# A change to a kernel

A Trainium2 kernel in raw Bass. Each change is traced through the code before it is run; then its result is given, and at the end why.

## The inputs

From the reference program:

~~~python
kernel_name = 'mk_adaln_d1_jaxref_r8_56bee1'
~~~

The reference program's inputs, by name, type and shape:

~~~text
L0_attn_x: float32 [1, 2048, 256]
L0_attn_q_w: float32 [256, 256]
L0_attn_k_w: float32 [256, 256]
L0_attn_v_w: float32 [256, 256]
L0_attn_g_w: float32 [256, 256]
L0_attn_out_w: float32 [256, 256]
L0_attn_fc1_w: float32 [256, 1024]
L0_attn_fc1_b: float32 [1024]
L0_attn_fc2_w: float32 [1024, 256]
L0_attn_fc2_b: float32 [256]
L0_attn_retn_norm_w: float32 [256]
L0_attn_final_norm_w: float32 [256]
L0_ffn_gate_w: float32 [16, 256]
L0_ffn_expert_gate_up: float32 [16, 352, 256]
L0_ffn_expert_down: float32 [16, 256, 176]
L0_ffn_shared_gate_up: float32 [1408, 256]
L0_ffn_shared_down: float32 [256, 704]
L0_ffn_shared_gate_vec: float32 [1, 256]
L0_c: float32 [1, 256]
L0_wmod: float32 [256, 1536]
~~~

## The kernel

This version passes the check below. Parts that the changes do not touch are left out, as marked.

~~~python
from contextlib import ExitStack
from dataclasses import dataclass
import numpy as np
import concourse.bass as bass
from concourse import mybir
F32 = mybir.dt.float32
F32R = mybir.dt.float32r
ALU = mybir.AluOpType
ACT = mybir.ActivationFunctionType
AX = mybir.AxisListType
P = 128
N = 2048
E = 256
KB = E // P
# ... lines 15 to 21 left out
NX = 16
NR = NX + 1
TOPK = 4
I = 176
IT = I - P
GU = 2 * I
SI = 704
SBLOCKS = 6
# ... lines 30 to 32 left out
ETILES = N * TOPK // P + NX
EUSED = ETILES - 1
ROW = E + 4
SPARE = N * TOPK
REGION = N + P
EMPTY = NX * REGION
G = 512
NG = N // G
TPG = G // P
# ... lines 42 to 44 left out
def shape_tables():
# ... lines 46 to 61 left out
    return {
        "t_trig": np.ascontiguousarray(trig.reshape(NT, P, 2, 2 * E)).astype(f32), "t_norm": tiled(norm),
        "t_causal": np.triu(np.ones((P, P), f32)), "t_smask": np.ascontiguousarray(state_mask).astype(f32),
        "t_parity": np.stack([1 - odd, odd], axis=1).astype(f32),
        "t_ident": np.eye(P, dtype=f32),
        "t_before": np.ascontiguousarray(np.broadcast_to(np.tril(np.ones((NX, NX), f32), -1)[None], (P, NX, NX))),
        "t_later": np.triu(np.ones((P, P), f32), 1),
        "t_route": np.ascontiguousarray(np.broadcast_to(np.concatenate([REGION * np.arange(NX, dtype=f32), P * np.arange(NX, dtype=f32),
                                                                        np.arange(ETILES, dtype=f32)])[None], (P, 2 * NX + ETILES))),
        "t_dest": ((np.arange(NT)[None, None, :] * P + s[:, None, None]) * TOPK + np.arange(TOPK)[None, :, None]).astype(np.int32),
# ... lines 72 to 74 left out
def per(count, t):
    return t * count + count
# ... lines 77 to 95 left out
def build(nc, io, out):
    ctx = ExitStack()
    dram = {n: nc.dram_tensor(n, shape, F32, kind="Internal").ap() for n, shape in (
        ("dispatched", (EMPTY + NX * P, ROW)), ("results", (N * TOPK + (4 + NX) * P, E)), ("x3_rows", (N, E)), ("x4_rows", (N, E)))}
    with ctx:
        scopes = [ctx]
        home = {}
        def sb(name, shape, dt=F32, side="left"):
            size = 4 * int(np.prod(shape[1:]))
            tensor = scopes[-1].enter_context(nc.sbuf_tensor(name, shape, dt, side=side))
            home[name] = nc.sbuf_base - size if side == "left" else nc.sbuf_top
            return tensor
        phase_sems = []
        def sem(name):
            phase_sems.append(nc.alloc_semaphore(name))
# ... lines 111 to 117 left out
        def wait(eng, s, value):
            if isinstance(value, int) and value <= 0:
                return
            eng.wait_ge(s, value)
# ... lines 122 to 125 left out
        weights = sb("weights", [P, TOPK, NT])
# ... lines 127 to 129 left out
        s_down = nc.alloc_semaphore("down_in")
        late = ctx.enter_context(ExitStack())
        with ExitStack() as routed:
            with ExitStack() as attended:
                scopes.append(attended)
# ... lines 135 to 143 left out
                def at(name, shape, dt=F32):
                    offset = place[0]
                    place[0] = offset + 4 * int(np.prod(shape[1:])) + 31 & ~31
                    return nc.alloc_sbuf_tensor_at(name, shape, dt, offset=offset)
# ... lines 148 to 150 left out
                scopes.append(late)
                rows = sb("rows", [P, NT, ROW], side="right")
                scopes.pop()
                scopes.append(routed)
# ... lines 155 to 163 left out
                forward = mlp(nc, io, sem, wait, alone, bank, ident, neghalf, modb, h_all, x2T, wf1, wf2, act1, a1, near, early, h3T,
                              rows, logits, order, chosen, before_tile, ebefore, wsg, dram, s_filled, retention.done)
                with nc.Block() as block:
                    @block.sync
                    def _(sp):
                        retention.sync(sp, forward)
                        forward.sync(sp)
                    @block.gpsimd
                    def _(pool):
                        retention.gpsimd(pool, forward)
                        forward.gpsimd(pool)
                    @block.scalar
                    def _(act):
                        retention.scalar(act, forward)
                        forward.scalar(act)
                    @block.vector
                    def _(dve):
                        retention.vector(dve, forward)
                        forward.vector(dve)
                    @block.tensor
                    def _(pe):
                        retention.tensor(pe, forward)
                        forward.tensor(pe)
                release_sems()
                scopes.pop()
            scopes.append(routed)
            place = [home["modb"]]
            def put(name, shape, dt=F32):
                home[name] = place[0] + 31 & ~31
                place[0] = home[name] + 4 * int(np.prod(shape[1:]))
                return nc.alloc_sbuf_tensor_at(name, shape, dt, offset=home[name])
            wgu = [put("wgu_hi", [P, KB, NX, GU], F32R)]
            assert place[0] >= home["x2T_hi"]
            last = forward.rows(NT - TPG)
            shared = shared_and_dispatch(nc, io, put, sem, wait, alone, bank, gb, weights, tile_expert, tile_row, h3T, rows, logits,
# ... lines 199 to 204 stand in the diff
            with nc.Block() as block:
                @block.sync
                def _(sp):
                    shared.sync(sp)
                    experts.sync(sp)
                @block.gpsimd
                def _(pool):
                    shared.gpsimd(pool)
                    experts.gpsimd(pool)
                @block.scalar
                def _(act):
                    shared.scalar(act)
                    experts.scalar(act)
                @block.vector
                def _(dve):
                    shared.vector(dve)
                    experts.vector(dve)
                @block.tensor
                def _(pe):
                    shared.tensor(pe)
                    experts.tensor(pe)
def attention(nc, io, sb, sem, wait, alone, bank, ident, neghalf, eps, modb, gb, h_all, x2T, wf1, wf2, wmod, w2_32):
    norm = sb("norm", [P, NT, H])
    causal = sb("causal", [P, P])
    parity = sb("parity", [P, 2])
    smask = sb("smask", [P, H, DH + 1])
    trig = sb("trig", [P, 2, 2, 2 * E])
    rw, fw = sb("rw", [P, KB]), sb("fw", [P, KB])
    rwk = sb("rwk", [P, KB])
    ccol, scol = sb("ccol", [P, KB]), sb("scol", [P, KB])
    sign = sb("sign", [P, E])
    rot1, rot2 = sb("rot1", [P, 2 * E]), sb("rot2", [P, 2 * E])
    probs = sb("probs", [P, H, P])
    wq32 = probs[:, :, :].rearrange("p (k n) s -> p k (n s)", k=KB)
# ... lines 239 to 265 left out
    names = """rwk wq_in0 wq_in1 fw_in wo_in w1_in w2_in wq_hi wq_lo wo_hi wo_lo w1_hi w1_lo w2_ga w2_hi w2_lo eps tables vecs wmod_in0 wmod_in1 wmod_in2 x_in0 x_in1 trig_in0 trig_in1
        silu_c mod_ps mod_sb sgn gates prep
        st6 mv ve rstd h1 h ssq mse rms hr hT_ps hT_hi hT_lo qk_ps vg_ps rope qk v sg qkT_ps qT kT sc_ps m0 m1 m2 m3 inter o_ps st_ps state
        oT oTT_ps rabs den den2 osq og oms omse orms y yT_ps yT_hi yT_lo out_ps x2 ssq2 mse2 rms2 x2r x2T_ps x2_hi x2_lo""".split()
    S = {n: sem("s_" + n) for n in names}
# ... lines 271 to 317 left out
    QKVG = [(k, cols, scale) for k in range(KB) for cols, scale in ((slice(0, E), rw), (slice(E, 2 * E), rwk), (slice(2 * E, 4 * E), rw))]
    def scalar(act, mlp):
        def load_table(dst, name):
            act.dma_start(dst[tuple([slice(None)] * len(dst.shape))], io[name]).then_inc(S["tables"], 16)
# ... lines 322 to 453 left out
    def gpsimd(pool, mlp):
# ... lines 455 to 463 left out
        def add_eps(src, ready, tmp, name, t):
            pool.wait_ge(S[ready], per(1, t))
            nc.gpsimd.tensor_tensor(tmp, src, eps[:, 0:1], ALU.add).then_inc(S[name], 1)
        def inverse_root(src, ready, dst, name, t, reader):
            pool.wait_ge(S[ready], per(1, t))
            wait(pool, S[reader], per(1, t - 2))
            nc.gpsimd.tensor_tensor(dst, src, neghalf[:, 0:1], ALU.pow).then_inc(S[name], 1)
# ... lines 471 to 532 left out
    def vector(dve, mlp):
        count = {}
        def step(name, ins):
            count[name] = count.get(name, 0) + 1
            ins.then_inc(S[name], 1)
            dve.wait_ge(S[name], count[name])
        dve.wait_ge(S["vecs"], 32)
        nc.vector.tensor_scalar(rwk[:, :], rw[:, :], float(DH) ** -0.5, None, ALU.mult).then_inc(S["rwk"], 1)
        def low_projections(k):
            for n in range(3 * k, 3 * k + 3):
                _, cols, scale = QKVG[n]
# ... lines 544 to 701 left out
        mlp.ahead.split(0)
# ... lines 703 to 708 left out
        mlp.ahead.split(1)
        of(split_x2T, NT - 3)
        of(residual, NT - 2)
        mlp.ahead.split(2)
        mlp.ahead.split(3)
        of(split_yT, NT - 1)
        of(split_x2T, NT - 2)
        mlp.ahead.split(4)
        of(residual, NT - 1)
        mlp.ahead.split(5)
        mlp.ahead.split(6)
        of(split_x2T, NT - 1)
        mlp.ahead.split(7)
    def tensor(pe, mlp):
# ... lines 723 to 734 left out
        def product3(dst, lhs, rhs, start, stop):
            nc.tensor.matmul(dst, lhs[0], rhs[0], start=start, stop=False)
            nc.tensor.matmul(dst, lhs[0], rhs[1], start=False, stop=False)
            return nc.tensor.matmul(dst, lhs[1], rhs[0], start=False, stop=stop)
# ... lines 739 to 877 left out
class Ahead:
# ... lines 879 to 885 left out
    split: object = None
    first_product: object = None
    second_product: object = None
def mlp(nc, io, sem, wait, alone, bank, ident, neghalf, modb, h_all, x2T, wf1, wf2, act1, a1, near, early, h3T,
# ... lines 890 to 892 left out
    h3 = early[:, 0:TPG * E].rearrange("p (t e) -> p t e", e=E)
    versus = early[:, TPG * E:(TPG + 2) * E].rearrange("p (t e x) -> p t e x", t=2, x=NX)
    STAGE = 10
    stage = rows[:, STAGE:NT, :].rearrange("p t c -> p (t c)")[:, 0:2 * KB * GU].rearrange("p (c k n) -> p c k n", c=2, k=KB)
    names = """st_in0 st_in1 w_hi w_lo zeros spare_in fill gab xb b1in b2in wr_in x_in0 x_in1 x_in2 x_in3 res1 res f_ps act a_hi a_lo fc2 x3
        st6 mv ve rstd xn h3 tr_ps h32 hi lo lg_ps lg versus ahead order chosen start before
        x3_out row_out0 row_out1 row_out2 row_out3 tab_in""".split()
    S = {n: sem("m_" + n) for n in names}
# ... lines 901 to 907 left out
    SCH = 2 * SI // GU
# ... lines 909 to 911 left out
    def chunk(n):
        cols = slice(n * GU, n * GU + GU)
        return stage[:, n % 2, :, :], [w[:, :, cols] for w in wsg]
    def sync(sp):
# ... lines 916 to 918 left out
        def load_shared(n):
            wait(sp, S["w_lo"], n - 1)
            sp.dma_start(stage[:, n % 2, :, :], io["shared_gu"].rearrange("(k p) n -> p k n", p=P)[:, :, n * GU:n * GU + GU]).then_inc(S[f"st_in{n % 2}"], 16)
# ... lines 922 to 933 left out
        sp.dma_start(ebefore[:, :, :], io["t_before"]).then_inc(S["tab_in"], 16)
# ... lines 935 to 940 left out
        for g in range(2, NG):
# ... lines 942 to 946 left out
        sp.wait_ge(S["x3_out"], 16 * (NT - TPG))
        for i in range(TPG):
            sp.wait_ge(S[f"row_out{i}"], 16 * (NG - 1))
# ... lines 950 to 977 left out
    def gpsimd(pool):
        for g in range(1, NG):
# ... lines 980 to 987 left out
    def gelu(g, b):
# ... lines 989 to 994 left out
        wait(act, S["a_lo"], n - 1)
        nc.scalar.activation(act1[:, b % 2, :], hidden[b % 2][:, :], ACT.Gelu_apprx_tanh, bias=b1[:, b:b + 1]).then_inc(S["act"], 1)
        act.wait_ge(S["act"], n + 1)
        wait(act, S["fc2"], n - 3)
        nc.scalar.copy(a1[0][:, b % RING, :], act1[:, b % 2, :]).then_inc(S["a_hi"], 1)
    ahead.gelu = lambda b: gelu(0, b)
    def scalar(act):
        for g in range(1, NG):
            for b in range(FB):
                gelu(g, b)
                if g == 1 and b < SCH:
                    st, dst = chunk(b)
                    act.wait_ge(S[f"st_in{b % 2}"], (b // 2 + 1) * 16)
                    nc.scalar.copy(dst[0], st).then_inc(S["w_hi"], 1)
                if b >= TAIL:
                    R.evacuate(g - 1, b - TAIL)
    def split(g, b):
        dve, n = nc.vector, g * FB + b
        dve.wait_ge(S["a_hi"], n + 1)
        nc.vector.tensor_tensor(a1[1][:, b % RING, :], act1[:, b % 2, :], a1[0][:, b % RING, :].bitcast(F32), ALU.subtract).then_inc(S["a_lo"], 1)
    ahead.split = lambda b: split(0, b)
    def vector(dve):
# ... lines 1017 to 1019 left out
        for g in range(1, NG):
            for b in range(FB):
                if g == 1 and 0 < b <= SCH:
                    st, dst = chunk(b - 1)
                    dve.wait_ge(S["w_hi"], b)
                    nc.vector.tensor_tensor(dst[1], st, dst[0].bitcast(F32), ALU.subtract).then_inc(S["w_lo"], 1)
# ... lines 1026 to 1028 left out
                split(g, b)
# ... lines 1030 to 1038 left out
                if g == 1 and b == FB - 3:
                    dve.wait_ge(S["tab_in"], 16)
# ... lines 1041 to 1063 left out
    def second_product(g, b):
        pe, n = nc.tensor, g * FB + b
        pe.wait_ge(S["a_lo"], n + 1)
# ... lines 1067 to 1074 left out
        for i in range(TPG):
            dst = outs[g % 2][i // 2][:, (i % 2) * E:(i % 2) * E + E]
            cols = slice(i * P, i * P + P)
            for j, (an, wn) in enumerate(((0, 0), (0, 1), (1, 0))):
                mm = nc.tensor.matmul(dst, a1[an][:, b % RING, cols], wf2[wn][:, b, :],
                                      start=(b == 0 and j == 0 and i % 2 == 0), stop=(b == FB - 1 and j == 2), skip_group_check=True)
        mm.then_inc(S["fc2"], 1)
    ahead.first_product, ahead.second_product = lambda b: first_product(0, b), lambda b: second_product(0, b)
    def tensor(pe):
        for g in range(1, NG):
# ... lines 1085 to 1100 left out
        for b in range(FB - SKEW, FB):
            second_product(NG - 1, b)
        R.route(NG - 2, TPG - 1)
# ... lines 1104 to 1107 left out
ROW_STEPS = """x3 st6 mv ve rstd xn h3 tr_ps h32 hi lo lg_ps lg versus ahead order chosen before x3_out row_out0 row_out1 row_out2 row_out3""".split()
# ... lines 1109 to 1124 left out
def normalised_rows(nc, sem, wait, alone, neghalf, ident, modb, h_all, near, early, h3T, rows, logits, order, chosen, before_tile,
                    ebefore, x3_tiles, outs, b_tr, b_lg, first, S):
    b1, b2, wr, xt, res, (st6, mv, ve, rstd), xn, hT32, fill, spare = near
    h3 = early[:, 0:TPG * E].rearrange("p (t e) -> p t e", e=E)
    versus = early[:, TPG * E:(TPG + 2) * E].rearrange("p (t e x) -> p t e x", t=2, x=NX)
    sp, pool, act, dve, pe = nc.sync, nc.gpsimd, nc.scalar, nc.vector, nc.tensor
    later = first > 0
    S = S if S else {n: sem("n_" + n) for n in ROW_STEPS}
# ... lines 1133 to 1136 left out
    def store(t, i):
        sp.wait_ge(S["x3"], upto(t))
        sp.dma_start(x3_tiles[t, :, :], h_all[:, t, :]).then_inc(S["x3_out"], 16)
        sp.wait_ge(S["h3"], upto(t))
        sp.dma_start(rows[:, t, 0:E], h3[:, i, :]).then_inc(S[f"row_out{i}"], 16)
# ... lines 1142 to 1153 left out
    def add_residual(g, i):
        t = g * TPG + i
        if not later:
            dve.wait_ge(S["fc2"], per(FB, g))
# ... lines 1158 to 1169 left out
    def centre(g, i):
        t, p = g * TPG + i, i % 2
        wait(dve, S["h3"], upto(t - 2))
        nc.vector.scalar_tensor_tensor(xn[:, p, :], h_all[:, t, :], mv[:, p, 0:1], modb[:, 4, :], ALU.subtract, ALU.mult).then_inc(S["xn"], 1)
    def modulate(g, i):
# ... lines 1175 to 1178 left out
        wait(dve, S[f"row_out{i}"], (g - first // TPG) * 16)
        nc.vector.scalar_tensor_tensor(h3[:, i, :], xn[:, p, :], rstd[:, p, :], modb[:, 3, :], ALU.mult, ALU.add).then_inc(S["h3"], 1)
# ... lines 1181 to 1197 left out
                                       versus[:, :, :, :], ALU.mult, ALU.is_lt).then_inc(S["ahead"], 1)
    def choose(g, h):
        t, u = g * TPG + 2 * h, g * 2 + h - pair0
        two = slice(t, t + 2)
        dve.wait_ge(S["ahead"], u + 1)
        nc.vector.tensor_reduce(order[:, two, :], versus[:, :, :, :], AX.X, ALU.add).then_inc(S["order"], 1)
        dve.wait_ge(S["order"], u + 1)
        nc.vector.tensor_scalar(chosen[:, two, :], order[:, two, :], TOPK - 0.5, None, ALU.is_lt).then_inc(S["chosen"], 1)
        dve.wait_ge(S["chosen"], u + 1)
        for n in range(2):
            wait(dve, S["before"], 2 * u + n)
            nc.vector.tensor_tensor(before_tile[:, t + n + 1, :], before_tile[:, t + n, :], chosen[:, t + n, :], ALU.add).then_inc(S["before"], 1)
    def transpose_h3(g, i):
        t = g * TPG + i
        pe.wait_ge(S["h3"], upto(t))
        wait(pe, S["h32"], upto(t - 1))
        for k in range(KB):
            tr = nc.tensor.transpose(b_tr[:, k * P:k * P + P], h3[:, i, k * P:k * P + P], ident[:, :])
        tr.then_inc(S["tr_ps"], 1)
    def route(g, i):
        t, p = g * TPG + i, i % 2
        pe.wait_ge(S["h32"], upto(t))
        wait(pe, S["lg"], t - kept)
        for k in range(KB):
            mm = nc.tensor.matmul(b_lg[:, 0:NR], hT32[:, p, k, :], wr[:, k, :], start=(k == 0), stop=(k == KB - 1))
        mm.then_inc(S["lg_ps"], 1)
    return Rows(S, store, inverse_std, evacuate, add_residual, stats, centre, modulate, low_part, keep_logits, compare, choose, transpose_h3, route)
def shared_and_dispatch(nc, io, sb, sem, wait, alone, bank, gb, weights, tile_expert, tile_row, h3T, rows, logits,
                        order, chosen, before_tile, ebefore, wsg, wgu, dram, s_filled, s_down, home, last):
    INT = mybir.dt.int32
    NB, LAST = SBLOCKS, SBLOCKS - 1
    bank = [bank[n] for n in (0, 3, 5, 7, 1, 4, 2, 6)]
    LG = NG - 1
    RING, SKEW = 3, 2
# ... lines 1232 to 1238 stand in the diff
    later, ones = sh[:, 0, 0:P], sh[:, 0, P:2 * P]
    table = sb("table", [P, 2 * NX + ETILES])
    region, steps, tile_no = table[:, 0:NX], table[:, NX:2 * NX], table[:, 2 * NX:2 * NX + ETILES]
    dest, unfilled = sb("dest", [P, TOPK, NT], INT), sb("unfilled", [P, NX], INT)
    best = sb("best", [P, NT])
    pick, slot = sb("pick", [P, NT, NX]), sb("slot", [P, TOPK, NT], INT)
    early_slots = nc.alloc_sbuf_tensor_at("early_slots", [P, EARLY, NX], F32, offset=home["fill"])
    late_slots, slot32, ez = ebefore[:, EARLY:NT, :], weights, chosen
    counted, used, end, gain = sb("counted", [NX, 1]), sb("used", [NX, 1]), sb("end", [NX, 1]), sb("gain", [NX, 2])
# ... lines 1248 to 1254 stand in the diff
    gate_b, up_b, b_rank, b_count = bank[0:2], bank[2:4], bank[6], bank[7]
    outs = [bank[4:6], bank[6:8]]
    NCHUNKS = 3
    x3_tiles = dram["x3_rows"].rearrange("(t p) e -> t p e", p=P)
    x4_tiles = dram["x4_rows"].rearrange("(t p) e -> t p e", p=P)
    def groups(body):
        for g in range(NG):
            body(g, g % 2)
# ... lines 1263 to 1269 stand in the diff
        count = [[0] * 6, [1] * 6, [2, 1, 2, 1, 2, 1], [2, 1, 2, 1, 2, 1]]
        start = NCHUNKS + sum(map(sum, count[:g])) + sum(count[g][:b])
        return range(start, start + count[g][b])
# ... lines 1273 to 1296 stand in the diff
        def store_x4(g, i):
# ... lines 1298 to 1330 stand in the diff
            sp.wait_ge(s_sent[t], 16 * TOPK)
    def store_last(sp):
        for i in range(TPG):
            sp.wait_ge(S["x4"], NT - TPG + i + 1)
            sp.dma_start(x4_tiles[NT - TPG + i, :, :], x4[:, i, :]).then_inc(S[f"x4_out{i}"], 16)
    def gpsimd(pool):
        nc.gpsimd.memset(rows[:, :, E:ROW], 0.0).then_inc(S["pad"], 1)
        nc.gpsimd.memset(ones[:, :], 1.0).then_inc(S["ones"], 1)
        nc.gpsimd.memset(gain[:, 0:1], 1.0).then_inc(S["gain"], 1)
        pool.wait_ge(S["pad"], 1)
        pool.wait_ge(s_filled, 16 * (NX // 4))
        def low_down(n):
            _, st, dst = chunk(n)
            pool.wait_ge(S["w_hi"], n + 1)
            nc.gpsimd.tensor_tensor(dst[1], st, dst[0].bitcast(F32), ALU.subtract).then_inc(S["wd_lo"], 1)
        PACE = 4
        sent = [0]
        def number(k, tiles):
            for t in tiles:
                wait(pool, s_sent[t], 16 * k)
            cols = slice(tiles[0], tiles[-1] + 1)
            nc.gpsimd.tensor_copy(rows[:, cols, E:E + 1].bitcast(INT), dest[:, k, cols].unsqueeze(2)).then_inc(S["col"], 1)
        def send(k, tiles, numbered, ready):
            pool.wait_ge(S["col"], numbered)
            pool.wait_ge(S["slots"], ready)
            for t in tiles:
                if sent[0] % PACE == 0:
                    pool.wait_ge(S["g_ps"], sent[0] // PACE + 1)
                sent[0] += 1
                pool.indirect_dma_start(out=dram["dispatched"], out_offset=bass.IndirectOffsetOnAxis(ap=slot[:, k, t:t + 1], axis=0),
                                        in_=rows[:, t, :], in_offset=None).then_inc(s_sent[t], 16)
        near, far = range(0, EARLY // 2), range(EARLY // 2, EARLY)
        near2, far2 = range(EARLY, EARLY + 3), range(EARLY + 3, NT)
        last.inverse_std(LG, 0)
        last.inverse_std(LG, 1)
        pool.wait_ge(S["tab_in"], 64)
        number(0, near)
        number(0, far)
        low_down(0)
        last.inverse_std(LG, 2)
        last.inverse_std(LG, 3)
        low_down(1)
        send(0, near, 1, 1)
        low_down(2)
        send(0, far, 2, 1)
        for k in range(1, TOPK):
            number(k, near)
            send(k, near, 2 * k + 1, k + 1)
            number(k, far)
            send(k, far, 2 * k + 2, k + 1)
        for i in range(TPG):
            pool.wait_ge(last.S[f"row_out{i}"], 16)
        done = 2 * TOPK
        number(0, near2)
        number(0, far2)
        send(0, near2, done + 1, TOPK + 1)
        send(0, far2, done + 2, TOPK + 1)
        for k in range(1, TOPK):
            number(k, near2)
            send(k, near2, done + 2 * k + 1, TOPK + k + 1)
            number(k, far2)
            send(k, far2, done + 2 * k + 2, TOPK + k + 1)
# ... lines 1393 to 1400 stand in the diff
            nc.scalar.activation(ez[:, :, :], ez[:, :, :], ACT.Exp).then_inc(S["exps"], 1)
# ... lines 1402 to 1408 stand in the diff
            wait(act, S["a_lo"], n - 1)
            nc.scalar.activation(hid[P - m:P, b % 2, :], gate_b[b % 2][0:m, :], ACT.Silu).then_inc(S["act"], 1)
        def high(g, b):
            n, m = g * NB + b, P if b < LAST else HROWS
            act.wait_ge(S["hid"], n + 1)
            wait(act, S["fc2"], n - 2)
            nc.scalar.copy(a1[0][0:m, b % RING, :], hid[0:m, b % 2, :]).then_inc(S["a_hi"], 1)
        silu(0, 0)
        high_down(0)
        last.evacuate(LG, 0)
        high(0, 0)
        silu(0, 1)
        last.evacuate(LG, 1)
        high_down(1)
        last.evacuate(LG, 2)
        high(0, 1)
        silu(0, 2)
        last.evacuate(LG, 3)
        high(0, 2)
        high_down(2)
        def body(g, q):
            for b in range(3 if g == 0 else 0, NB):
                silu(g, b)
# ... lines 1432 to 1444 stand in the diff
            dve.wait_ge(S["w_hi"], n + 1)
            nc.vector.tensor_tensor(dst[1], st, dst[0].bitcast(F32), ALU.subtract).then_inc(S["w_lo"], 1)
        done = [0]
        def chain(ins):
            done[0] += 1
            ins.then_inc(S["chain"], 1)
            dve.wait_ge(S["chain"], done[0])
        def flat(x):
            return x[:, :, :].rearrange("p t e -> p (t e)")
        def rank_early():
            dve.wait_ge(S["tab_in"], 64)
            dve.wait_ge(S["rank_ps"], 1)
            ranked = b_rank[:, 0:EARLY * NX].rearrange("p (t e) -> p t e", e=NX)
            nc.vector.tensor_tensor(early_slots[:, :, :], ranked, region.unsqueeze(1).broadcast_to([P, EARLY, NX]), ALU.add).then_inc(S["first"], 1)
            dve.wait_ge(S["first"], 1)
        def rank_late():
            dve.wait_ge(S["rank_ps"], 2)
            ranked = b_rank[:, 0:(NT - EARLY) * NX].rearrange("p (t e) -> p t e", e=NX)
            chain(nc.vector.tensor_tensor(late_slots, ranked, region.unsqueeze(1).broadcast_to([P, NT - EARLY, NX]), ALU.add))
        def slots(k, late):
            tiles = slice(EARLY, NT) if late else slice(0, EARLY)
            chain(nc.vector.scalar_tensor_tensor(pick[:, tiles, :], order[:, tiles, :], float(k), late_slots if late else early_slots[:, :, :],
                                                 ALU.is_equal, ALU.mult))
            chain(nc.vector.tensor_reduce(slot32[:, k, tiles], pick[:, tiles, :], AX.X, ALU.add))
            nc.vector.tensor_copy(slot[:, k, tiles], slot32[:, k, tiles]).then_inc(S["slots"], 1)
        def tiles_of_experts():
            dve.wait_ge(S["count_ps"], 1)
            nc.vector.tensor_tensor(first_free[:, :], b_count[0:1, NX:2 * NX], region[0:1, :], ALU.add).then_inc(S["free"], 1)
            chain(nc.vector.tensor_copy(counted[:, :], b_count[0:NX, 0:1]))
            chain(nc.vector.tensor_scalar(above, steps[0:NX, :], counted[:, 0:1], None, ALU.is_lt))
            chain(nc.vector.tensor_reduce(used[:, :], above, AX.X, ALU.add))
            nc.vector.tensor_scalar(gain[:, 1:2], used[:, :], -float(P), float(REGION), ALU.mult, ALU.add).then_inc(S["gain"], 1)
        def ends_of_experts():
            dve.wait_ge(S["base_ps"], 1)
# ... lines 1479 to 1491 left out
        def weigh(k):
            chain(nc.vector.scalar_tensor_tensor(flat(pick), flat(order), float(k), flat(ez), ALU.is_equal, ALU.mult))
            chain(nc.vector.tensor_reduce(weights[:, k, :], pick[:, :, :], AX.X, ALU.add))
        def share():
            chain(nc.vector.tensor_reduce(wsum[:, :], weights[:, :, :].rearrange("p k t -> p t k"), AX.X, ALU.add))
            chain(nc.vector.reciprocal(wrec[:, :], wsum[:, :]))
            nc.vector.tensor_tensor(weights[:, :, :], weights[:, :, :], wrec[:, :].unsqueeze(1).broadcast_to([P, TOPK, NT]), ALU.mult).then_inc(S["weighed"], 1)
        def product(g, b):
            n = g * NB + b
            dve.wait_ge(S["act"], n + 1)
            if b < LAST:
                dve.wait_ge(S["u_ps"], g * LAST + b + 1)
                nc.vector.tensor_tensor(hid[:, b % 2, :], hid[:, b % 2, :], up_b[b % 2][:, :], ALU.mult).then_inc(S["hid"], 1)
            else:
                nc.vector.tensor_tensor(hid[0:HROWS, b % 2, :], hid[HROWS:P, b % 2, :], gate_b[b % 2][HROWS:P, :], ALU.mult).then_inc(S["hid"], 1)
        def low_hidden(g, b):
            n = g * NB + b
            dve.wait_ge(S["a_hi"], n + 1)
            wait(dve, S["fc2"], n - 2)
            if b < LAST:
                nc.vector.tensor_tensor(a1[1][:, b % RING, :], hid[:, b % 2, :], a1[0][:, b % RING, :].bitcast(F32), ALU.subtract).then_inc(S["a_lo"], 1)
            else:
                nc.vector.tensor_tensor(a1[0][HROWS:P, b % RING, :], hid[0:HROWS, b % 2, :], a1[0][0:HROWS, b % RING, :].bitcast(F32),
                                        ALU.subtract).then_inc(S["a_lo"], 1)
        def add_shared(g, i, q):
            t, p = g * TPG + i, i % 2
            dve.wait_ge(S["fc2"], per(NB, g))
            wait(dve, S["x4"], per(1, t - 2))
            nc.vector.scalar_tensor_tensor(sh[:, p, :], outs[q][i // 2][:, (i % 2) * E:(i % 2) * E + E], sgate[:, bass.ds(t, 1)],
                                           gb[:, :], ALU.mult, ALU.mult).then_inc(S["sh"], 1)
            dve.wait_ge(S["sh"], per(1, t))
            dve.wait_ge(S[f"x_in{i}"], g * 16 + 16)
            nc.vector.tensor_tensor(x4[:, i, :], sh[:, p, :], x4[:, i, :], ALU.add).then_inc(S["x4"], 1)
# ... lines 1525 to 1527 left out
        def first_blocks():
# ... lines 1529 to 1538 left out
            slots(0, False)
# ... lines 1540 to 1554 left out
            slots(1, False)
            last.compare(LG, 0)
            hidden(0, 2)
            last.low_part(LG, 2)
            last.keep_logits(LG, 2)
            last.choose(LG, 0)
            slots(2, False)
            last.low_part(LG, 3)
            last.keep_logits(LG, 3)
            last.compare(LG, 1)
            last.choose(LG, 1)
        def route(g, b):
            if g == 0 and b == 3:
                tiles_of_experts()
                slots(3, False)
                rank_late()
                slots(0, True)
            elif g == 0 and b == 4:
                ends_of_experts()
                less_best()
                slots(1, True)
            elif g == 0:
                slots(2, True)
            elif g == 1 and b == 0:
                experts_of_tiles()
                shared_gate()
                slots(3, True)
            elif g == 1 and b < 5:
                weigh(b - 1)
            elif g == 1:
                share()
        def body(g, q):
            if g == 0:
                first_blocks()
            for b in range(3 if g == 0 else 0, NB):
                if b == SKEW and g > 0:
                    for i in range(TPG):
# ... lines 1592 to 1602 stand in the diff
            add_shared(NG - 1, i, (NG - 1) % 2)
    def tensor(pe):
        def ranks(tiles):
            width = len(tiles) * NX
            cols = slice(tiles[0], tiles[-1] + 1)
            nc.tensor.matmul(b_rank[:, 0:width], ones[:, :], before_tile[:, cols, :], start=True, stop=False)
            nc.tensor.matmul(b_rank[:, 0:width], later[:, :], chosen[:, cols, :], start=False, stop=True).then_inc(S["rank_ps"], 1)
        def early_ranks():
            pe.wait_ge(S["ones"], 1)
            pe.wait_ge(S["tab_in"], 64)
            ranks(range(EARLY))
        def count():
            pe.wait_ge(last.S["before"], 2 + TPG)
            nc.tensor.matmul(b_count[0:NX, 0:1], before_tile[:, NT, :], ones[:, 0:1], start=True, stop=True)
            nc.tensor.matmul(b_count[0:1, NX:2 * NX], ones[:, 0:1], before_tile[:, NT, :], start=True, stop=True).then_inc(S["count_ps"], 1)
            ranks(range(EARLY, NT))
        def base_of_experts():
            pe.wait_ge(S["gain"], 2)
            pe.wait_ge(S["free"], 1)
            nc.tensor.matmul(b_count[0:NX, 0:1], later[0:NX, 0:NX], used[:, :], start=True, stop=True).then_inc(S["base_ps"], 1)
        def tiles_of_experts():
            pe.wait_ge(S["gain"], 3)
            nc.tensor.matmul(b_count[0:1, 0:ETILES], gain[:, 0:1], passed, start=True, stop=True)
            nc.tensor.matmul(b_count[0:1, ETILES:2 * ETILES], gain[:, 1:2], passed, start=True, stop=True).then_inc(S["tiles_ps"], 1)
        def first_product(g, b):
            n = g * NB + b
            cols = bass.ds(g * G, G)
            for part, dst, done in ((0, gate_b, "g_ps"), (SFULL * P, up_b, "u_ps")):
                if b == LAST and done == "u_ps":
                    continue
                start = part + b * P if b < LAST else 2 * SFULL * P
                wait(pe, S["act" if done == "g_ps" and b != 1 else "hid"], n - 1)
                for k in range(KB):
                    for i, (wn, xn_) in enumerate(((0, 0), (0, 1), (1, 0))):
                        mm = nc.tensor.matmul(dst[b % 2][:, :], wsg[wn][:, k, start:start + P], h3T[xn_][:, k, cols],
                                              start=(k == 0 and i == 0), stop=(k == KB - 1 and i == 2))
                mm.then_inc(S[done], 1)
        def second_product(g, b, q):
            n = g * NB + b
            if isinstance(g, int) and g == 0:
                pe.wait_ge(S["wd_lo"], b // 2 + 1)
            pe.wait_ge(S["a_lo"], n + 1)
            if g == 0 and b == 0:
                pe.wait_ge(last.S["x3"], TPG)
            if b == 0:
                wait(pe, S["sh"], (g - 1) * TPG)
                if isinstance(g, int) and g == 1:
                    pe.wait_ge(S["tiles"], 2)
            for i in range(TPG):
                dst = outs[q][i // 2][:, (i % 2) * E:(i % 2) * E + E]
                for an, wn, m in ((0, 0, P), (0, 1, P), (1, 0, P)) if b < LAST else ((0, 0, P), (0, 1, HROWS)):
                    mm = nc.tensor.matmul(dst, a1[an][0:m, b % RING, i * P:i * P + P], wsd[wn][0:m, b, :],
                                          start=(b == 0 and an + wn == 0 and i % 2 == 0), stop=(b == LAST and wn == 1), skip_group_check=True)
            mm.then_inc(S["fc2"], 1)
# ... lines 1657 to 1674 left out
        count()
# ... lines 1676 to 1678 left out
        def body(g, q):
            for b in range(NB if g else 0):
                first_product(g, b)
                if g == 1 and b == 0:
                    tiles_of_experts()
                if b >= SKEW:
                    second_product(g, b - SKEW, q)
                else:
                    second_product(g - 1, NB - SKEW + b, 1 - q)
        groups(body)
        for b in range(NB - SKEW, NB):
            second_product(NG - 1, b, (NG - 1) % 2)
    done = dict(S, store_last=store_last, wda=wda, pieces=NX + NX // 2)
    return Stage(sync, gpsimd, scalar, vector, tensor, done)
def experts_and_combine(nc, io, sem, wait, alone, bank, ident, gb, weights, tile_expert, tile_row, wgu, rows, dram, s_down, out, home, before):
    INT = mybir.dt.int32
    bank = [bank[n] for n in (0, 3, 5, 7, 1, 4, 2, 6)]
    XR, YR = 16, 4
    TROWS = P // 2
    place = [0]
    def at(name, shape, dt=F32):
        offset = place[0] + 31 & ~31
        place[0] = offset + 4 * int(np.prod(shape[1:]))
        return nc.alloc_sbuf_tensor_at(name, shape, dt, offset=offset)
    wda = before["wda"]
    place[0] = home["wsg_lo"]
    xe = [at(f"xe{r}", [P, ROW]) for r in range(XR)]
    xT = [at(f"xT_{n}", [P, 2, KB, P], F32R) for n in ("hi", "lo")]
    place[0] = home["hid"]
    wdt = at("wdt", [P, NX, E], F32R)
    place[0] = home["ebefore"]
    sg, hx = at("e_sg", [P, 2, I]), at("hx", [P, 2, 2 * P])
    place[0] = home["wsd_hi"]
    hT = [at(f"e_hT_{n}", [P, 4, 2 * P], F32R) for n in ("hi", "lo")]
    yb = at("yb", [P, YR, E])
    names = "x4_in w_hi w_lo zero xT_ps x_hi x_lo gu_ps sg hx hT_ps h_hi h_lo y_ps y".split()
    S = {n: sem("e_" + n) for n in names}
    s_in = [sem(f"e_in{r}") for r in range(XR)]
    s_sent = [sem(f"e_sent{r}") for r in range(YR)]
# ... lines 1718 to 1724 stand in the diff
    res = dram["results"][0:N * TOPK, :].rearrange("(t p k) e -> t p k e", k=TOPK, p=P)
    out_tiles = out.rearrange("a (t p) e -> (a t) p e", p=P)
    t_bank, gu_bank, hT_bank, y_bank = bank[0:2], bank[2:4], bank[4:6], bank[6:8]
    dispatched = dram["dispatched"]
    NCH = 4
    LAG = 4
    def chunk(n):
        c = slice(4 * n, 4 * n + 4)
        return rows[:, c, 0:E], wdt[:, c, :]
    def sent_in_all(r):
        return (EUSED - r + YR - 1) // YR * 16
    def sent(j, r):
        return (j - r % YR) * (16 // YR) + 16
    def pipeline(eng, body):
        for t in range(XR):
            body(t, t % XR, lambda lag, t=t: t - lag >= 0)
        whole = EUSED // XR * XR
        with eng.Fori(1, EUSED // XR) as j:
            for r in range(XR):
                body(j * XR + r, r, lambda lag: True)
        for t in range(whole, EUSED + LAG):
            body(t, t % XR, lambda lag, t=t: t - lag < EUSED)
    def sync(sp):
        sp.wait_ge(before["g_ps"], SBLOCKS * NG)
        sp.wait_ge(before["tiles"], 2)
        def body(j, r, live):
            if live(0):
                wait(sp, s_sent[r % YR], sent(j - XR, r))
                row = sp.value_load(tile_row[0:1, bass.ds(j, 1)], min_val=0, max_val=EMPTY + (NX - 1) * P)
                sp.dma_start(xe[r][:, 0:E + 1], dispatched[bass.ds(row, P), 0:E + 1]).then_inc(s_in[r], 16)
            if isinstance(j, int) and j == 3:
                sp.dma_start(rows[:, :, 0:E], io["expert_rest"]).then_inc(s_down, 16)
            if isinstance(j, int) and j == 7:
                before["store_last"](sp)
            if isinstance(j, int) and j == XR - 1:
                for i in range(TPG):
                    sp.wait_ge(before[f"x4_out{i}"], 16 * NG)
                sp.wait_ge(S["w_lo"], NCH)
# ... lines 1763 to 1781 left out
    def scalar(act):
        def high_w(n):
            if n == 0:
                act.wait_ge(s_down, 16)
                act.wait_ge(before["fc2"], SBLOCKS * NG)
            st, dst = chunk(n)
            nc.scalar.copy(dst, st).then_inc(S["w_hi"], 1)
# ... lines 1789 to 1809 left out
        for t in range(NT):
            act.wait_ge(s_sum[TOPK - 1], t + 1)
            act.dma_start(out_tiles[t, :, :], acc[:, t, :]).then_inc(s_out, 16)
        act.wait_ge(s_out, 16 * NT)
    def vector(dve):
        def low_w(n):
            dve.wait_ge(S["w_hi"], n + 1)
            st, dst = chunk(n)
            nc.vector.tensor_tensor(dst[TROWS:P], st[TROWS:P], dst[TROWS:P].bitcast(F32), ALU.subtract).then_inc(S["w_lo"], 1)
# ... lines 1819 to 1823 left out
        def product(j, p):
# ... lines 1825 to 1828 left out
            nc.vector.tensor_tensor(twice, sg[:, p, P:I].unsqueeze(1).broadcast_to([P, 2, IT]),
                                    gu_bank[p][:, I + P:GU].unsqueeze(1).broadcast_to([P, 2, IT]), ALU.mult).then_inc(S["hx"], 1)
# ... lines 1831 to 1854 left out
        for t in range(0, NT, 2):
            for k in range(TOPK):
                add(t, k)
                add(t + 1, k)
    def tensor(pe):
        pe.wait_ge(before["tiles"], 2)
        def transpose_x(j, r):
            if isinstance(j, int) and j < 2:
                pe.wait_ge(before["act"], SBLOCKS * NG - 1 + j)
                pe.wait_ge(before["hid"], SBLOCKS * NG - 1 + j)
# ... lines 1865 to 1874 left out
        def gate_up(j, p, e):
            pe.wait_ge(S["x_lo"], per(1, j))
            wait(pe, S["hx"], per(1, j - 2))
            for k in range(KB):
                for i, (xn_, wn) in enumerate(((0, 0), (0, 1), (1, 0))):
                    mm = nc.tensor.matmul(gu_bank[p][:, 0:GU], xT[xn_][:, p, k, :], wgu[wn][:, k, e, :],
                                          start=(k == 0 and i == 0), stop=(k == KB - 1 and i == 2))
            mm.then_inc(S["gu_ps"], 1)
        def transpose_h(j, p):
            if isinstance(j, int) and j == 0:
                pe.wait_ge(before["sh"], NT - TPG)
# ... lines 1886 to 1890 left out
        def down(j, r, e):
# ... lines 1892 to 1894 left out
            for i, (hn, wn) in enumerate(((0, 0), (0, 1), (1, 0))):
                nc.tensor.matmul(y_bank[p][:, 0:E], hT[hn][:, r % 4, 0:P], wda[wn][:, e, :], start=(i == 0), stop=False)
# ... lines 1897 to 1899 left out
        def body(j, r, live):
# ... lines 1901 to 1903 left out
            if isinstance(j, int) and j == LAG:
                pe.wait_ge(S["w_lo"], NCH)
                pe.wait_ge(before["w_lo"], before["pieces"])
                pe.wait_ge(before["sh"], NT)
# ... lines 1908 to 1913 left out
def kernel(**inputs):
# ... lines 1915 to 1922 left out
    flat = lambda a: np.ascontiguousarray(a)
    arrays["expert_gu"] = flat(np.transpose(inputs["L0_ffn_expert_gate_up"], (2, 0, 1)))
    arrays["expert_d"] = flat(np.transpose(inputs["L0_ffn_expert_down"], (2, 0, 1)))
    gu, down = np.transpose(inputs["L0_ffn_shared_gate_up"]), np.transpose(inputs["L0_ffn_shared_down"])
    full = SFULL * P
    arrays["shared_gu"] = flat(np.concatenate([gu[:, 0:full], gu[:, SI:SI + full], gu[:, full:SI], gu[:, SI + full:]], axis=1))
# ... lines 1929 to 1931 left out
    arrays["shared_d"] = flat(np.concatenate([down, down[full:SI]]))
# ... lines 1933 to 1938 left out
~~~

## The check

Each version is built for the chip and then run in the instruction-level simulator with its race detector on. The run must end, and the outputs must be finite and agree with the reference within bounds. A version can fail by a data race, a semaphore race, a deadlock, NaN or inf, wrong values, a read of memory that it has not written, or a refusal by the build. The simulator fills memory that was never written with NaN and refuses most reads of bytes that still belong to an earlier tile.

## Change 1, to the kernel above

~~~diff
--- before.py
+++ after.py
@@ -199,6 +199,7 @@
                                          order, chosen, before_tile, ebefore, wsg, wgu, dram, s_filled, s_down, home, last)
             assert place[0] <= home["b1"]
             wgu.append(put("wgu_lo", [P, KB, NX, GU], F32R))
+            wgu.append(nc.alloc_sbuf_tensor_at("wgu_raw", [P, KB, NX, GU], F32, offset=home["wgu_lo"]))
             assert place[0] <= home["wsg_lo"]
             experts = experts_and_combine(nc, io, sem, wait, alone, bank, ident, gb, weights, tile_expert, tile_row, wgu, rows, dram,
                                           s_down, out, home, shared.done)
@@ -1232,7 +1233,9 @@
     wsd = [sb(f"wsd_{n}", [P, NB, E], F32R) for n in ("hi", "lo")]
     hid = sb("hid", [P, 2, G])
     a1 = [sb(f"s_a1_{n}", [P, RING, G], F32R) for n in ("hi", "lo")]
-    stage = sb("stage", [P, 2, KB, GU])
+    stage = sb("stage", [P, 2, 2, E])
+    wsd_raw = nc.alloc_sbuf_tensor_at("wsd_raw", [P, NB, E], F32, offset=home["wsd_lo"])
+    wda_raw = nc.alloc_sbuf_tensor_at("wda_raw", [P, NX, E], F32, offset=home["h3T_lo"])
     wda = [nc.alloc_sbuf_tensor_at(f"wda_{n}", [P, NX, E], F32R, offset=home[f"h3T_{n}"]) for n in ("hi", "lo")]
     x4, sh = sb("s_x4", [P, TPG, E]), sb("sh", [P, 2, E])
     sgate = sb("sgate", [P, NT])
@@ -1248,7 +1251,7 @@
     above, passed = pick[0:NX, 0, :], pick[0:NX, 1:1 + ETILES // NX, :].rearrange("p t e -> p (t e)")
     first_free = sb("first_free", [1, NX], INT)
     wsum, wrec = sb("wsum", [P, NT]), sb("wrec", [P, NT])
-    names = """tab_in ones st_in0 st_in1 w_hi wd_lo w_lo z_ps g_ps u_ps act hid a_hi a_lo fc2 x_in0 x_in1 x_in2 x_in3 sh x4 x4_out0 x4_out1 x4_out2 x4_out3
+    names = """tab_in ones down_in0 down_in1 down_in2 gu_in0 gu_in1 gu_in2 gu_in3 wd_in0 wd_in1 wd_in2 wd_in3 w_hi wd_lo w_lo z_ps g_ps u_ps act hid a_hi a_lo fc2 x_in0 x_in1 x_in2 x_in3 sh x4 x4_out0 x4_out1 x4_out2 x4_out3
         chain ez exps rank_ps count_ps base_ps tiles_ps first slots pad col tiles free gain weighed""".split()
     S = {n: sem("r_" + n) for n in names}
     s_sent = [sem(f"r_sent{t}") for t in range(NT)]
@@ -1263,7 +1266,7 @@
     def chunk(n):
         b = 2 * n
         return (io["shared_d"][b * P:(b + 2) * P, :].rearrange("(b p) n -> p b n", p=P),
-                stage[:, n % 2, :, 0:E], [w[:, b:b + 2, :] for w in wsd])
+                wsd_raw[:, b:b + 2, :], [w[:, b:b + 2, :] for w in wsd])
     DOWN = NCHUNKS + NX
     PAIRED = [(e // 2) * 2 + (e % 2) * NX // 2 for e in range(NX // 2)]
     def pieces(g, b):
@@ -1273,24 +1276,20 @@
     def piece(n):
         if n < DOWN:
             e = n - NCHUNKS
-            return n, stage[:, n % 2, :, :], [w[:, :, e, :] for w in wgu], 0
-        e = PAIRED[n - DOWN]
-        half = stage[:, n % 2, :, :].rearrange("p k n -> p (k n)")[:, 0:2 * E].rearrange("p (e n) -> p e n", e=2)
-        return n, half, [w[:, e:e + 2, :] for w in wda], NB * (e % (NX // 2) // 2 + 1)
+            return wgu[2][:, :, e, :], [w[:, :, e, :] for w in wgu[0:2]], S[f"gu_in{e // 4}"], 16 * 4
+        d = n - DOWN
+        e = PAIRED[d]
+        return (wda_raw[:, e:e + 2, :] if d < NX // 2 - 2 else stage[:, d % 2, :, :], [w[:, e:e + 2, :] for w in wda],
+                S[f"wd_in{d // 2}"], 16 * 2)
     def sync(sp):
         def load_down(n):
             src, st, _ = chunk(n)
-            wait(sp, S["wd_lo"], n - 1)
-            sp.dma_start(st, src).then_inc(S[f"st_in{n % 2}"], 16)
+            sp.dma_start(st, src).then_inc(S[f"down_in{n}"], 16)
         experts_gu = io["expert_gu"].rearrange("(k p) e n -> e p k n", p=P)
         def load_piece(n):
-            n, st, _, _ = piece(n)
-            if n - 2 < NCHUNKS:
-                sp.wait_ge(S["wd_lo"], n - 1)
-            else:
-                sp.wait_ge(S["w_lo"], n - 1 - NCHUNKS)
+            st, _, landed, _ = piece(n)
             src = experts_gu[n - NCHUNKS, :, :, :] if n < DOWN else io["expert_d"][0:P, PAIRED[n - DOWN]:PAIRED[n - DOWN] + 2, :]
-            sp.dma_start(st, src).then_inc(S[f"st_in{n % 2}"], 16)
+            sp.dma_start(st, src).then_inc(landed, 16)
         def load_x3(g, i):
             wait(sp, S[f"x4_out{i}"], g * 16)
             sp.dma_start(x4[:, i, :], x3_tiles[g * TPG + i, :, :]).then_inc(S[f"x_in{i}"], 16)
@@ -1298,33 +1297,36 @@
             sp.wait_ge(S["x4"], g * TPG + i + 1)
             sp.dma_start(x4_tiles[g * TPG + i, :, :], x4[:, i, :]).then_inc(S[f"x4_out{i}"], 16)
         def fill_up(e):
-            if e == 0:
-                sp.wait_ge(S["free"], 1)
             row = sp.value_load(first_free[0:1, e:e + 1], min_val=0, max_val=EMPTY)
             sp.dma_start(dram["dispatched"][bass.ds(row, P), 0:E], gb[:, :]).then_inc(s_filled, 16)
             with nc.allow_non_contiguous_dma(reason="one index per row"):
                 sp.dma_start(dram["dispatched"][bass.ds(row, P), E:E + 1].bitcast(INT), unfilled[:, e:e + 1]).then_inc(s_filled, 16)
         def body(g, q):
-            for b in range(NB):
-                if g == 1 and b >= 2:
-                    for e in range((b - 2) * NX // 4, (b - 1) * NX // 4):
-                        fill_up(e)
-                if g and b == 4:
-                    for n in range(TPG):
-                        store_x4(g - 1, n)
-                for n in pieces(g, b):
-                    load_piece(n)
-            if g == LG:
-                sp.wait_ge(last.S["x3_out"], 16 * TPG)
+            if g:
+                sp.wait_ge(S["g_ps"], NB * g)
+                for d in (2 * g - 2, 2 * g - 1):
+                    load_piece(DOWN + d)
+                for n in range(TPG):
+                    store_x4(g - 1, n)
             for i in range(TPG):
                 load_x3(g, i)
+            if g == 0:
+                sp.wait_ge(S["free"], 1)
+                sp.wait_ge(last.S["x3_out"], 16 * TPG)
+                for i in range(TPG):
+                    sp.wait_ge(last.S[f"row_out{i}"], 16)
+                for e in range(NX):
+                    load_piece(NCHUNKS + e)
+                for e in range(NX):
+                    fill_up(e)
+                for d in (NX // 2 - 2, NX // 2 - 1):
+                    load_piece(DOWN + d)
         for dst, name in ((later, "t_later"), (table, "t_route"), (dest, "t_dest"), (unfilled, "t_unfilled")):
             sp.dma_start(dst[tuple([slice(None)] * len(dst.shape))], io[name]).then_inc(S["tab_in"], 16)
-        load_down(0)
-        load_down(1)
+        for n in range(NCHUNKS):
+            load_down(n)
         for i in range(TPG):
             last.store(NT - TPG + i, i)
-        load_down(2)
         groups(body)
         sp.wait_ge(s_filled, 16 * (NX // 4 + 2 * NX))
         for t in range(NT):
@@ -1393,8 +1395,8 @@
         for t in range(NT):
             pool.wait_ge(s_sent[t], 16 * TOPK)
     def scalar(act):
-        def split(st, dst, n, p):
-            act.wait_ge(S[f"st_in{p}"], 16 * (n // 2 + 1))
+        def split(st, dst, landed, count):
+            act.wait_ge(landed, count)
             nc.scalar.copy(dst[0], st).then_inc(S["w_hi"], 1)
         def exponentials():
             act.wait_ge(S["ez"], 1)
@@ -1402,7 +1404,7 @@
             nc.scalar.activation(sgate[:, :], logits[:, :, NX], ACT.Exp, scale=-1.0).then_inc(S["exps"], 1)
         def high_down(n):
             _, st, dst = chunk(n)
-            split(st, dst, n, n % 2)
+            split(st, dst, S[f"down_in{n}"], 16)
         def silu(g, b):
             n, m = g * NB + b, P if b < LAST else HROWS
             act.wait_ge(S["g_ps"], n + 1)
@@ -1432,13 +1434,10 @@
                 high(g, b)
                 if g == 0 and b == NB - 1:
                     exponentials()
-                if g == 1 and b == 0:
-                    act.wait_ge(last.S["h3"], TPG)
-                    act.wait_ge(last.S["x3_out"], 16 * TPG)
                 for n in pieces(g, b):
-                    n, st, dst, read = piece(n)
-                    wait(act, S["g_ps"], read)
-                    split(st, dst, n, n % 2)
+                    if n >= DOWN + NX // 2 - 2:
+                        act.wait_ge(S["g_ps"], NB * NG)
+                    split(*piece(n))
         groups(body)
     def vector(dve):
         def low(st, dst, n):
@@ -1592,11 +1591,8 @@
                         add_shared(g - 1, i, 1 - q)
                 hidden(g, b)
                 route(g, b)
-                if g == 1 and b == 0:
-                    for i in range(TPG):
-                        dve.wait_ge(last.S[f"row_out{i}"], 16)
                 for n in pieces(g, b):
-                    n, st, dst, _ = piece(n)
+                    st, dst, _, _ = piece(n)
                     low(st, dst, n)
         groups(body)
         for i in range(TPG):
@@ -1718,7 +1714,7 @@
     s_ys = [sem(f"c_ys{t}") for t in range(NT)]
     s_sum = [sem(f"c_sum{k}") for k in range(TOPK)]
     s_out = sem("c_out")
-    flat = [w[:, :, :, :].rearrange("p k e n -> p (k e n)").bitcast(F32) for w in wgu]
+    flat = [w[:, :, :, :].rearrange("p k e n -> p (k e n)").bitcast(F32) for w in wgu[0:2]]
     TILES_IN = KB * NX * GU // (TOPK * E)
     ys = [flat[t // TILES_IN][:, (t % TILES_IN) * TOPK * E:(t % TILES_IN + 1) * TOPK * E].rearrange("p (k e) -> p k e", e=E) for t in range(NT)]
     acc = wda[1][:, :, :].bitcast(F32)
~~~

### Trace

**Step 1. Hunks in order.**
- Build: `wgu_raw` (F32) is added over `wgu_lo`.
- Shared buffers: `stage` shrinks to `[P,2,2,E]`. `wsd_raw` lies over `wsd_lo`, and `wda_raw` over `h3T_lo`, which is also `wda_lo`.
- Semaphores: `st_in0/1` go. `down_in0..2`, `gu_in0..3` and `wd_in0..3` arrive.
- `chunk`/`piece`: sources become the raw views. Each piece returns its semaphore and count.
- `sync`: load waits on `wd_lo`/`w_lo` go. All 16 gate-up loads and the fill-ups move into g = 0 after `free`. Down pieces follow `g_ps`.
- `scalar`: the waits on `h3` and `x3_out` go; a `g_ps` wait stays for the last two pieces.
- `vector`: the `row_out` waits go.
- Experts: `flat` uses `wgu[0:2]`.

**Step 2. In-place splits.** ACT copies `st` to `dst[0]`, then `low` computes `dst[1] = st - dst[0]`, where `st` and `dst[1]` have equal addresses and shapes. It waits `w_hi >= n+1` first. Each element is read and written at one place, so there is no shifted overlap. For pieces d = 6, 7 the source is `stage[:, d % 2]`, two `[2,E]` slots used once each. The operands are in SBUF and legal.

**Step 3. Down chunks.** `load_down(0..2)` fills `wsd_raw` blocks 0-1, 2-3 and 4-5, which is exactly NB = 6. Each has its own semaphore, waited to 16. Pool subtracts after `w_hi >= n+1`. PE reads block b after `wd_lo >= b // 2 + 1`. This closes.

**Step 4. Piece counts.** DOWN = 3 + 16 = 19. g = 1 takes n = 3..8, g = 2 takes 9..17, and g = 3 takes 18..26. That is 24 pieces, equal to NX + NX/2. `gu_in` gets four increments of 16 and is waited to 64. `wd_in` gets two and is waited to 32. Each wait is for the full total, so no partial completion can satisfy it.

**Step 5. Do the `wda_raw` loads overwrite live `h3T_lo`?** `h3T_lo` is two k planes of 8192 bytes, and one expert's 256 words take 1024 bytes. PAIRED is 0, 8, 2, 10, 4, 12, 6, 14. Pieces e = 0 and 8 cover bytes 0-2047 of each plane, which is columns 0-511, or group 0. They are loaded at g = 1 after `g_ps >= 6`. e = 2, 10 wait for 12, and e = 4, 12 for 18. The last `g_ps` of a group follows all its up products, and matmuls complete in program order, as the Trainium skill's TensorE page states. e = 6, 14 go through `stage`, and ACT waits `g_ps >= 24` before writing `wda_hi`. DVE follows through `w_hi`. This closes for all groups.

**Step 6. Can that 24 deadlock?** n = 25 is met by ACT at g = 3, b = 4. PE needs `first_product(3,5)`, whose wait is `act >= 22`, reached by `silu(3,3)`. Before it comes `second_product(3,2)`, needing `a_lo >= 21`, which does not depend on piece 25. ACT can be released. SP at g = 3 needs `g_ps >= 18`, then issues d = 4, 5, needed only at n = 23. No cycle is visible.

**Step 7. Fill-ups moved earlier.** `fill_up` follows `free`, which follows `count()`, which waits on `last.S["before"]`. That depends on Pool's `inverse_std` calls, which come after Pool's `s_filled >= 64`. The new increments therefore cannot meet that early wait. The final count 16 * (4 + 32) is unchanged.

**Step 8. What lives under `wgu_lo` when the gate-up DMAs start?** `wgu_lo` takes 2 * 16 * 352 * 4 = 45056 bytes. The build asserts that the shared buffers end at or before `home["b1"]` and that `wgu_lo` ends at or before `home["wsg_lo"]`. So the region starts at or before `b1` and runs over the `near` buffers, and by the old `row_out` waits over `early` as well. Formerly DVE first wrote it at g = 1, b = 0. Now SP writes it by DMA in g = 0.

SP waits `free >= 1`, `x3_out >= 64` and `row_out{i} >= 16`. `row_out` covers the stores that read `h3`. `free` follows the last `choose`, hence the reads of `versus` and, through the logits, PE's reads of `wr` and `hT32`. The removed ACT waits on `h3` and `x3_out`, which protected `modb` and `h_all` under `wgu_hi`, are inherited through `gu_in`.

**Step 9. Is `early_slots` also finished?** It is `alloc_sbuf_tensor_at("early_slots", [P, EARLY, NX], F32, offset=home["fill"])`, and `fill` is one of the `near` buffers. `rank_early` writes it, and `slots(k, False)` reads it for k = 0..3. k = 0, 1, 2 are in `first_blocks`. The fourth is in `route` at g = 0, b = 3:

`tiles_of_experts()` then `slots(3, False)`.

The first DVE tensor op of `tiles_of_experts` is the addition into `first_free` with `.then_inc(S["free"], 1)`. Three chained operations and the `gain` write follow, and only then does `slots(3, False)` read `early_slots`. So `free = 1` is published before that read. `x3_out` and `row_out` come from SP's own stores and say nothing about it. `load_x3(0, i)` has no wait at g = 0. SP may issue `load_piece(3)` to `load_piece(18)` while DVE is still ahead of the read.

Together the pieces cover every byte of `wgu_raw`, so whichever expert's columns hold `fill` are written. The exact offset of `fill` is in left-out lines. The printed bounds and the tuple order put it between `b1` and `wsg_lo`, and the near buffers ahead of it look small beside 45056 bytes. In the older order DVE's own chain separated this read from its later write. The new writer is another queue, and no semaphore connects the two.

**Step 10. Remaining places.** `load_x3` and `store_x4` keep their counts. `x3_out` is now waited before any later x3 load that needs the last tiles. `flat` over `wgu[0:2]` indexes hi and lo as before. `stage` shrinks from 5632 to 4096 bytes, so space is not the risk. The semaphore total cannot be formed from the printed lines, with nine more than before.

**Step 11. Weighing.** The in-place splits, down pieces and counts hold. The gate-up loads over `near` are released by `free`, one `slots` call too early for `early_slots`. The missing order is there on every schedule, whether or not the DMA's latency hides it in time. The race detector should report an SP DMA write against DVE's read. The remaining doubt is the unseen address of `fill`.

Verdict before the run: it fails with a data race (chance of passing: 23 in 100).

### Result

The version failed with a data race.

~~~text
RaceCondition: Single-core race (core 0)
WRITE(wgu_raw_4695) without proper synchronization with prior op READ(early_slots_4686) which is DVE instruction #603, but this WRITE is only synchronized with DVE instructions through #598. The current op is SDMA packets on HWDGE queue of SP (qSPDynamicHW) engines 0,1,2,3,4,5,6,7,8,9,10,11,12,13,14,15 (#123 on engine 0).
Prior Instruction I-7517 : DVE TensorScalarPtr out=[dt.float32@pick_4684_set:[[256, 128], [1, 160]]] in=[dt.float32@order_set:[[256, 128], [1, 160]], 3, dt.float32@early_slots_4686_set:[[160, 128], [1, 160]]] op0=AluOpType.is_equal reverse0=False op1=AluOpType.mult reverse1=False apply_transpose=False is_tensor_scalar_addr=False is_scalar_tensor_tensor=True is_tensor_tensor_scan=False negate_second_output=False  update:S[r_chain]++1
Current Instruction I-4765 :  SP DMACopy out=[dt.float32@wgu_raw_4695_set+3168:[[11264, 128], [5632, 2], [1, 352]]] in=[dt.float32@expert_gu_set+3168:[[5632, 128], [720896, 2], [1, 352]]] queue=qSPDynamicHW mode=Copy oob_is_err=True cce_op=AluOpType.bypass single_packet=False ant_dge_precooked=True  update:S[r_gu_in2]+=16
~~~

## Trying a fix

Step 9 found it. DVE #603 is the `pick` operation of `slots(3, False)`, with scalar 3, reading `early_slots`; #598 is the `free` increment. The SP write at offset 3168 = 9 * 352, on `gu_in2`, is expert 9's load. SP needs the fourth `slots` increment.

~~~diff
--- before.py
+++ after.py
@@ -1313,4 +1313,5 @@
             if g == 0:
                 sp.wait_ge(S["free"], 1)
+                sp.wait_ge(S["slots"], 4)
                 sp.wait_ge(last.S["x3_out"], 16 * TPG)
                 for i in range(TPG):
~~~

The fourth `slots` increment follows the chained reads of `early_slots`, so every gate-up load is ordered after them. Pool already waits for the same count, and later increments come from DVE in order. Between `free` and that increment DVE waits only on its own chain, so no cycle arises. The main risk is a second overlap under `wgu_raw` in the left-out lines, or a fault in the moved down loads that this race hid. Chance of passing: 85 in 100.

The patched version passed the check.

The run confirms that waiting for the fourth `slots` increment orders all gate-up loads after DVE's last `early_slots` read, and that no second fault shows under the check; the patched version was not run on a chip. The patch cures the fault. It gives up the overlap of those loads with DVE's work after `free`, and it delays `fill_up` too, which needed only `free`.

## Why change 1 failed

Before the change DVE itself first wrote `wgu_lo`, in group 1, so its own order and the `S["chain"]` wait after the read protected `early_slots`.

The rule is in the Trainium skill's architecture page: engines run independently, and unsynchronised access to the same memory is a real hazard. A chip could therefore compute wrong slots. This was not run on a chip.

The trace in hindsight. The forecast was right. Step 9 decided it: it named `early_slots`, the early `free` increment, the fourth `slots` call and SP's DMA as writer. One line of step 1 is too broad: "Down pieces follow `g_ps`" holds for d = 0 to 5, while SP loads d = 6 and 7 into `stage` in group 0 without that wait, as steps 2 and 5 have it. It did not affect the verdict.

Step 9 placed `fill` by inference, since its offset is in left-out lines; the message settles that expert 9's columns overlap `early_slots`. Step 8's coverage of `early`, and of `h_all` under `wgu_hi`, also leans on unprinted layout; `modb` is where the printed `place = [home["modb"]]` starts `wgu_hi`. The patched version keeps the down loads and counts of steps 3 to 7, and its pass settles for the check that these hold.

To carry over. When a buffer's first writer moves to another engine or to a DMA queue, list every tensor aliased under it and check that, for each one, some wait, explicit drain or barrier before the new write orders it after that tensor's last use, directly or through a chain of waits. An increment made earlier inside the same helper is not enough.
